# A change to a kernel

A Trainium2 kernel in Tile for eight cores. Each change is traced through the code before it is run; then its result is given, and at the end why.

## The inputs

From the reference program:

~~~python
kernel_name = 'mk_conv_seq_d1_conv_nhwc512_4b5a4b'
_drawn_inputs = setup_float32
def setup_float32(seed: int = 0):
    np.random.seed(seed)
    _w = jnp.asarray
    def _rec_inputs():
        import jax
        import jax.numpy as jnp
        _gk = jax.random.key(0)
        x = 7.22e-05 + 1 * jax.random.normal(jax.random.fold_in(_gk, 1), (8, 32, 64, 512), jnp.float32)
        return x
    x = _rec_inputs()
    def _L0_conv_setup():
        import jax, jax.numpy as jnp
        import numpy as np
        IN_DIM = 512
        REDUCED = IN_DIM // 8
        B, C, H, W = (8, 32, 64, IN_DIM)
        key = jax.random.key(0)
        ks = jax.random.split(key, 9)
        s_in = 1.0 / np.sqrt(IN_DIM)
        inp = {'x': jax.random.normal(ks[0], (B, C, H, W), dtype=jnp.float32), 'wq': jax.random.uniform(ks[1], (IN_DIM, REDUCED), jnp.float32, -s_in, s_in), 'bq': jax.random.uniform(ks[2], (REDUCED,), jnp.float32, -s_in, s_in), 'wk': jax.random.uniform(ks[3], (IN_DIM, REDUCED), jnp.float32, -s_in, s_in), 'bk': jax.random.uniform(ks[4], (REDUCED,), jnp.float32, -s_in, s_in), 'wv': jax.random.uniform(ks[5], (IN_DIM, IN_DIM), jnp.float32, -s_in, s_in), 'bv': jax.random.uniform(ks[6], (IN_DIM,), jnp.float32, -s_in, s_in), 'wo': jax.random.uniform(ks[7], (IN_DIM, IN_DIM), jnp.float32, -s_in, s_in), 'bo': jax.random.uniform(ks[8], (IN_DIM,), jnp.float32, -s_in, s_in)}
        return inp
    _L0_conv_all = _L0_conv_setup()
    _L0_conv_in = {k: v for k, v in _L0_conv_all.items() if k in ('wq', 'bq', 'wk', 'bk', 'wv', 'bv', 'wo', 'bo', )}
    del _L0_conv_all
    return {
        "x": x,
        "L0_conv_wq": _L0_conv_in["wq"],
        "L0_conv_bq": _L0_conv_in["bq"],
        "L0_conv_wk": _L0_conv_in["wk"],
        "L0_conv_bk": _L0_conv_in["bk"],
        "L0_conv_wv": _L0_conv_in["wv"],
        "L0_conv_bv": _L0_conv_in["bv"],
        "L0_conv_wo": _L0_conv_in["wo"],
        "L0_conv_bo": _L0_conv_in["bo"],
    }
def setup_float32(seed=0):
    import zlib
    import numpy as np
    out = dict(_drawn_inputs(seed))
    spreads = {}
    factors = {'L0_conv_bq': 7.045, 'L0_conv_bk': 8.0, 'L0_conv_bv': 3.793}
    for name, (base, spread) in spreads.items():
        noise = np.random.default_rng([zlib.crc32(name.encode()), seed]).standard_normal(out[name].shape)
        drawn = base * np.exp(spread * noise) if base else spread * noise
        out[name] = jnp.asarray(drawn.astype(out[name].dtype))
    for name, factor in factors.items():
        out[name] = (out[name] * factor).astype(out[name].dtype)
    return out
def setup_inputs():
    return {k: jnp.asarray(v).astype(jnp.bfloat16) for k, v in setup_float32(0).items()}
~~~

## The kernel

This version passes the check below.

~~~python
from concourse import bass, mybir
from concourse.libnrt import (
    PhysicalAddress,
    get_dma_mask_from_physical,
    logical_to_physical_core_id,
)
from concourse.kernels.custom_comms.operand import DstId, remote_transfer
from concourse.masks import make_identity
BF = mybir.dt.bfloat16
F32 = mybir.dt.float32
ACT = mybir.ActivationFunctionType
ALU = mybir.AluOpType
AX = mybir.AxisListType
CORES = ("core_a", "core_b", "hbm")
GROUP = [list(range(8))]
P = 128
NT = 16
D = 512
DRAM_ROUNDS = 5
SAFE_SQ = 3844.0
NEAR, FAR = (1, 4), (4, 8)
PIECES = {t: [(0, 256), (256, 256)] for t in range(16)}
ROUNDS = [(t, 0, D, (1, 8)) for t in range(13)]
ROUNDS += [(t, c0, n, (1, 8)) for t in (13, 14, 15) for c0, n in PIECES[t]][:-1]
ROUNDS += [(15, 256, 256, NEAR), (15, 256, 256, FAR)]
def input_shard_spec():
    return {
        "x": (CORES, None, None, None),
        "L0_conv_wv": (CORES, None),
    }
def kernel(tc, ins, outs):
    nc = tc.nc
    x = ins["x"].rearrange("o c h w -> (o c h) w").rearrange("(p t) d -> p t d", t=NT)
    wv, bv = ins["L0_conv_wv"], ins["L0_conv_bv"]
    wq, bq = ins["L0_conv_wq"], ins["L0_conv_bq"]
    wk, bk = ins["L0_conv_wk"], ins["L0_conv_bk"]
    wo, bo = ins["L0_conv_wo"], ins["L0_conv_bo"]
    out = outs[0].rearrange("b c h w -> b (c h) w").rearrange("b (p t) w -> p b t w", t=NT)
    with (
        tc.sbuf_pool(name="keep", bufs=1) as keep,
        tc.sbuf_pool(name="exp", bufs=2) as expool,
        tc.tile_pool(name="dland", bufs=1, space=bass.MemoryType.DRAM) as dpool,
        tc.sbuf_pool(name="small", bufs=4) as small,
    ):
        land = [
            keep.tile([P, b - a, n], BF, name=f"land{i}")
            if i >= DRAM_ROUNDS
            else dpool.tile([b - a, P, n], BF, name=f"land{i}")
            for i, (_, _, n, (a, b)) in enumerate(ROUNDS)
        ]
        W = keep.tile([P, 4, D], BF, name="W")
        with tc.collective(
            replica_groups=GROUP,
            shared_outs=[W[:], *(l[:] for l in land)],
            sems=1 + len(ROUNDS),
        ) as cc:
            body(tc, nc, cc, keep, expool, small, land, W, x, wv, bv, wq, bq, wk, bk, wo, bo, out)
def body(tc, nc, cc, keep, expool, small, land, W, x, wv, bv, wq, bq, wk, bk, wo, bo, out):
    xs = keep.tile([P, NT, D], BF, name="xs")
    xT = keep.tile([P, 4, NT * P], BF, name="xT")
    qk = keep.tile([P, NT * P], BF, name="qk")
    kq = keep.tile([P, NT * P], BF, name="kq")
    V = keep.tile([P, NT, 513], BF, name="V")
    wqk = keep.tile([P, 4, P], BF, name="wqk")
    wos = keep.tile([P, 4, D], BF, name="wos")
    wvb = keep.tile([65, D], BF, name="wvb")
    wvT = keep.tile([P, 4, 65], BF, name="wvT")
    bqkf = keep.tile([P, 1], F32, name="bqkf")
    bos = keep.tile([65, D], BF, name="bos")
    ones = keep.tile([65, P], BF, name="ones")
    bb = keep.tile([P, D], F32, name="bb")
    Wr = keep.tile([65, D], BF, name="Wr")
    ident = keep.tile([P, P], BF, name="ident")
    zero = keep.tile([P, D], BF, name="zero")
    sq = keep.tile([P, NT * P], BF, name="sq")
    sel = keep.tile([P, 2], BF, name="sel")
    nmax = keep.tile([P, 2], BF, name="nmax")
    bound = keep.tile([1, 4], F32, name="bound")
    flag = keep.tile([1, 1], mybir.dt.int32, name="flag")
    nc.vector.memset(zero[:], 0.0)
    nc.vector.memset(ident[:], 0.0)
    make_identity(nc, ident[:], nomemset=True)
    nc.sync.dma_start(out=xs[:, 0:2, :], in_=x[:, 0:2, :])
    nc.scalar.dma_start(out=xs[:, 2:4, :], in_=x[:, 2:4, :])
    nc.gpsimd.dma_start(out=bqkf[0:64, :], in_=bq[:].rearrange("(d o) -> d o", o=1))
    nc.gpsimd.dma_start(out=bqkf[64:128, :], in_=bk[:].rearrange("(d o) -> d o", o=1))
    nc.gpsimd.dma_start(out=bos[64:65, :], in_=bo[:].rearrange("(o d) -> o d", o=1))
    nc.sync.dma_start(out=wvb[0:64, :], in_=wv[:, :])
    nc.scalar.dma_start(out=wvb[64:65, :], in_=bv[:].rearrange("(o d) -> o d", o=1))
    nc.sync.dma_start(out=wqk[:, :, 0:64], in_=wq[:, :].rearrange("(p c) r -> p c r", c=4))
    nc.scalar.dma_start(out=wqk[:, :, 64:128], in_=wk[:, :].rearrange("(p c) r -> p c r", c=4))
    nc.sync.dma_start(out=xs[:, 4:8, :], in_=x[:, 4:8, :])
    nc.scalar.dma_start(out=wos[:], in_=wo[:, :].rearrange("(c p) e -> p c e", p=P))
    nc.sync.dma_start(out=xs[:, 8:12, :], in_=x[:, 8:12, :])
    nc.sync.dma_start(out=xs[:, 12:16, :], in_=x[:, 12:16, :])
    nc.scalar.activation(bound[0:1, 2:3], zero[0:1, 0:1], ACT.Exp)
    nc.vector.memset(ones[:], 0.0)
    nc.vector.memset(ones[64:65, :], 1.0)
    nc.vector.memset(bos[0:64, :], 0.0)
    nc.vector.memset(V[:, :, 256:257], 1.0)
    nc.vector.memset(sel[:], 0.0)
    nc.vector.memset(sel[0:64, 0:1], 1.0)
    nc.vector.memset(sel[64:128, 1:2], 1.0)
    def xpose(pse, psa, c):
        sl = slice(c * D, (c + 1) * D)
        pt = [psa.tile([P, 2, 4, P], BF, name="pt", tag="a") for h in range(2)]
        for dc in range(4):
            for tl in range(4):
                nc.tensor.transpose(
                    pt[dc // 2][:, dc % 2, tl, :], xs[:, 4 * c + tl, :].rearrange("p (f c) -> p c f", c=4)[:, dc], ident[:]
                )
        for h in range(2):
            cp = nc.scalar.copy if h and c else nc.vector.tensor_copy
            cp(xT[:, 2 * h : 2 * h + 2, sl], pt[h][:].rearrange("p a b c -> p a (b c)"))
    def project(pse, psa, c):
        sl = slice(c * D, (c + 1) * D)
        pq = psa.tile([P, D], F32, name="pq", tag="a")
        for dc in range(4):
            nc.tensor.matmul(pq[:], wqk[:, dc, :], xT[:, dc, sl], start=dc == 0, stop=dc == 3)
        nc.vector.tensor_scalar(qk[:, sl], pq[:], bqkf[:, 0:1], None, op0=ALU.add)
        nc.vector.tensor_copy(kq[0:64, sl], qk[64:128, sl])
        nc.vector.tensor_copy(kq[64:128, sl], qk[0:64, sl])
        nc.gpsimd.tensor_tensor(sq[:, sl], qk[:, sl], qk[:, sl], ALU.mult)
    def wshard_t(pse, psa):
        pt = pse.tile([P, 4, 66], BF, name="ptw", tag="e")
        for m in range(4):
            nc.tensor.transpose(pt[:, m, 0:65], wvb[:, m * P : (m + 1) * P], ident[0:65, 0:65])
        nc.vector.tensor_copy(wvT[:], pt[:, :, 0:65])
    def wshard_mm(pse, psa):
        pw = pse.tile([65, D], F32, name="pw", tag="e")
        for m in range(4):
            nc.tensor.matmul(pw[:], wvT[:, m, :], wos[:, m, :], start=m == 0, stop=m == 3)
        nc.scalar.copy(Wr[:], pw[:])
        inc = cc.remote_dma_broadcast_einops(
            W[:], Wr[0:64, :], remote_sem=cc.sems[0], repeat="R (p c) f -> S (R p) c f", sizes={"c": 4}
        )
        cc.wait_inc(cc.sems[0], inc, acquire=[W[:]])
    def bias_rows(pse, psa):
        pb = pse.tile([P, D], F32, name="pb", tag="e")
        nc.tensor.matmul(pb[:], ones[:], Wr[:], start=True, stop=False)
        nc.tensor.matmul(pb[:], ones[:], bos[:], start=False, stop=True)
        nc.vector.tensor_copy(bb[:], pb[:])
    def norms(pse, psa):
        pn = psa.tile([P, NT, 2], F32, name="pn", tag="a")
        for t in range(NT):
            nc.tensor.matmul(pn[:, t, :], sq[:, t * P : (t + 1) * P], sel[:], start=True, stop=True)
        nc.vector.reduce_max(nmax[:], pn[:].rearrange("p t s -> p s t"), axis=AX.X)
    def check(pse, psa):
        pr = psa.tile([1, 2, P], F32, name="pr", tag="a")
        for s in range(2):
            nc.tensor.matmul(pr[:, s, :], nmax[:, s : s + 1], ident[:], start=True, stop=True)
        nc.vector.reduce_max(bound[:, 0:2], pr[:], axis=AX.X)
        nc.vector.tensor_tensor(bound[:, 2:3], bound[:, 0:1], bound[:, 1:2], ALU.mult)
        nc.vector.tensor_scalar(flag[:], bound[:, 2:3], SAFE_SQ, None, op0=ALU.is_le)
    def exact(pse, psa, scratch):
        prob = scratch[:, 0:2].rearrange("p a b c -> p (a b c)")
        probT = scratch[:, 2:4].rearrange("p a b c -> p (a b c)").rearrange("p (k q) -> p k q", q=P)
        with tc.For_i(0, NT) as t:
            ts = bass.ds(t * P, P)
            xt = xs[:, bass.ds(t, 1), :].rearrange("p o f -> p (o f)")
            mx = small.tile([P, 3], F32, name="mx")
            rec = small.tile([P, 1], F32, name="rec")
            pes = []
            for h in range(2):
                pe = pse.tile([P, 2, D], F32, name="pes", tag="e")
                pes.append(pe)
                for i in range(2):
                    ks = slice((2 * h + i) * D, (2 * h + i + 1) * D)
                    nc.tensor.matmul(pe[:, i, :], qk[0:64, ts], kq[0:64, ks], start=True, stop=True)
                nc.vector.reduce_max(mx[:, h : h + 1], pe[:].rearrange("p a b -> p (a b)"), axis=AX.X)
            nc.vector.tensor_tensor(mx[:, 2:3], mx[:, 0:1], mx[:, 1:2], ALU.max)
            nc.vector.tensor_scalar(mx[:, 2:3], mx[:, 2:3], -1.0, None, op0=ALU.mult)
            for h in range(2):
                nc.scalar.activation(
                    prob[:, 2 * h * D : 2 * (h + 1) * D], pes[h][:].rearrange("p a b -> p (a b)"), ACT.Exp, bias=mx[:, 2:3]
                )
            for h in range(2):
                pt = psa.tile([P, 8, P], BF, name="ptx", tag="a")
                for k in range(8):
                    nc.tensor.transpose(pt[:, k, :], prob[:, (8 * h + k) * P : (8 * h + k + 1) * P], ident[:])
                nc.vector.tensor_copy(probT[:, 8 * h : 8 * h + 8], pt[:])
            pv = [psa.tile([P, D], F32, name="pvx", tag="a") for h in range(2)]
            for k in range(NT):
                for h in range(2):
                    n = 257 - h
                    nc.tensor.matmul(
                        pv[h][:, 0:n], probT[:, k, :], V[:, k, 257 * h : 257 * h + n], start=k == 0, stop=k == NT - 1
                    )
            nc.vector.reciprocal(rec[:], pv[0][:, 256:257])
            for h in range(2):
                cs = slice(256 * h, 256 * h + 256)
                nc.vector.scalar_tensor_tensor(
                    xt[:, cs], pv[h][:, 0:256], rec[:, 0:1], xt[:, cs], op0=ALU.mult, op1=ALU.add
                )
        nc.gpsimd.memset(V[:, :, 0:256], 0.0)
        nc.gpsimd.memset(V[:, :, 257:513], 0.0)
        nc.gpsimd.memset(qk[:], 0.0)
        nc.gpsimd.memset(kq[:], 0.0)
        nc.gpsimd.memset(ex[0][:], 1.0)
    ex = {}
    def energy(pse, psa, j, kp):
        if j >= 4:
            return
        if j not in ex:
            ex[j] = expool.tile([P, 8, 2, D], BF, name="ex", tag="ex")
        pe = pse.tile([P, 2, D], F32, name="pe", tag="e")
        js = slice(j * D, (j + 1) * D)
        a, b = slice(2 * kp * P, (2 * kp + 1) * P), slice((2 * kp + 1) * P, (2 * kp + 2) * P)
        nc.tensor.matmul(pe[:, 0, :], kq[0:64, a], qk[0:64, js], start=True, stop=True)
        nc.tensor.matmul(pe[:, 1, :], qk[64:128, b], kq[64:128, js], start=True, stop=True)
        nc.scalar.activation(ex[j][:, kp], pe[:], ACT.Exp)
    def vproj(pse, psa, t):
        pv = psa.tile([P, D], F32, name="pv", tag="a")
        for dc in range(4):
            nc.tensor.matmul(pv[:], xT[:, dc, t * P : (t + 1) * P], W[:, dc, :], start=dc == 0, stop=dc == 3)
        nc.vector.tensor_tensor(V[:, t, 0:256], pv[:, 0:256], bb[:, 0:256], ALU.add)
        nc.vector.tensor_tensor(V[:, t, 257:513], pv[:, 256:512], bb[:, 256:512], ALU.add)
    rec = {}
    def attn(pse, psa, t, c0, n):
        j, tl = divmod(t, 4)
        pv = psa.tile([P, D], F32, name="po", tag="a")
        v0, w = (0, n + 1) if c0 == 0 else (c0 + 1, n)
        for k in range(16):
            lhs = ex[j][:, k // 2, k % 2, tl * P : (tl + 1) * P]
            nc.tensor.matmul(pv[:, 0:w], lhs, V[:, k, v0 : v0 + w], start=k == 0, stop=k == 15)
        if c0 == 0:
            rec[t] = small.tile([P, 1], F32, name="rec")
            nc.vector.reciprocal(rec[t][:], pv[:, 256:257])
        cs = slice(c0, c0 + n)
        nc.vector.scalar_tensor_tensor(xs[:, t, cs], pv[:, 0:n], rec[t][:, 0:1], xs[:, t, cs], op0=ALU.mult, op1=ALU.add)
        for i, (rt, r0, rn, _) in enumerate(ROUNDS):
            if rt == t and r0 + rn == c0 + n:
                send(i)
    def send(i):
        t, c0, n, (first, last) = ROUNDS[i]
        cs = slice(c0, c0 + n)
        arrive = sum(16 if r < 4 else 8 for r in range(first, last))
        own = nc.scalar if t >= 13 else nc.sync
        engines = [mybir.EngineType.Pool, mybir.EngineType.SP] + [mybir.EngineType.Activation] * (t >= 13)
        for arm in tc.SwitchCoreId(engines, n=512):
            rank = arm.logical % 8
            if rank == 0:
                if first == 1:
                    own.dma_start(out=out[:, 0, t, cs], in_=xs[:, t, cs])
                cc.wait_inc(cc.sems[1 + i], arrive, acquire=[land[i][:]])
                src = land[i][:] if i >= DRAM_ROUNDS else land[i][:].rearrange("b p f -> p b f")
                nc.sync.dma_start(out=out[:, first:last, t, cs], in_=src)
            elif first <= rank < last:
                dst = PhysicalAddress.from_phys(
                    logical_to_physical_core_id(arm.logical - rank, arm.node_id_4, trn_type="TRN2"), node_id=arm.node_id_4
                )
                mask = get_dma_mask_from_physical(arm.pa.phys, dst.phys)
                assert bin(mask).count("1") == (16 if rank < 4 else 8), (arm, mask)
                cc.remote_dma(
                    land[i][:, rank - first, :] if i >= DRAM_ROUNDS else land[i][rank - first],
                    xs[:, t, cs],
                    remote_sem=cc.sems[1 + i],
                    pid=dst.pnc,
                    routing_id=dst.rid,
                    dma_engine_mask=mask,
                )
    with tc.manual_schedule(engines={mybir.EngineType.PE}):
        with tc.psum_pool(name="pe", bufs=2) as pse, tc.psum_pool(name="pa", bufs=4) as psa:
            for i in range(6):
                warm = psa.tile([P, D], F32, name="warm", tag="a")
                nc.tensor.matmul(warm[:], zero[:, 0:P], zero[:], start=True, stop=True)
            xpose(pse, psa, 0)
            wshard_t(pse, psa)
            project(pse, psa, 0)
            xpose(pse, psa, 1)
            wshard_mm(pse, psa)
            project(pse, psa, 1)
            xpose(pse, psa, 2)
            energy(pse, psa, 0, 0)
            energy(pse, psa, 0, 1)
            project(pse, psa, 2)
            xpose(pse, psa, 3)
            bias_rows(pse, psa)
            project(pse, psa, 3)
            for t in range(NT):
                vproj(pse, psa, t)
                if t in (4, 9, 15):
                    kp = {4: 2, 9: 4, 15: 6}[t]
                    energy(pse, psa, 0, kp)
                    energy(pse, psa, 0, kp + 1)
                if t == 3:
                    norms(pse, psa)
                if t == 7:
                    check(pse, psa)
            safe = nc.values_load(flag[0:1, 0:1], min_val=0, max_val=1)
            ex[1] = expool.tile([P, 8, 2, D], BF, name="ex", tag="ex")
            with tc.If(safe == 0):
                exact(pse, psa, ex[1])
        with (
            tc.psum_pool(name="pe2", bufs=3, reuse_waits="tile") as pse,
            tc.psum_pool(name="pa2", bufs=2, reuse_waits="tile") as psa,
        ):
            pairs = [(j, kp) for j in range(1, 4) for kp in range(8)]
            g = 0
            for t in range(NT):
                for c0, n in PIECES[t]:
                    if g % 3 == 1:
                        for j, kp in pairs[g - 1 : g + 2]:
                            energy(pse, psa, j, kp)
                    attn(pse, psa, t, c0, n)
                    g += 1
~~~

## The check

Each version is built for the chip and then run in the instruction-level simulator with its race detector on. The run must end, and the outputs must be finite and agree with the reference within bounds. A version can fail by a data race, a semaphore race, a deadlock, NaN or inf, wrong values, a read of memory that it has not written, or a refusal by the build. The simulator fills memory that was never written with NaN and refuses most reads of bytes that still belong to an earlier tile. Tile gives a tile its slot at its first write; tiles of one tag take their slots in the order in which the code first writes them, while other ready work may be reordered; a deadlock over slots is found when the kernel is built. The race detector takes semaphore waits and drains, with what follows from them, as order. Queue order serves between TensorE's matmuls and transposes, except in the row-tile case below; on another engine it does not order a compute instruction's write after an earlier compute instruction's read, whatever the distance. It also counts as data races, when nothing orders them, two engines on one PSUM bank and 32-partition quadrant, reads included; two matmuls from different row tiles of one tiling mode into one bank and quadrant; and two Pool instructions in which different Q7 cores both read or both write the same 16 partitions, the cores being counted from each operand's start partition. A wait on an engine's compute instruction covers its earlier compute instructions. Most reads of SBUF or PSUM bytes last written under another tensor's name are refused, padding included.

## Change 1, to the kernel above

~~~diff
--- before.py
+++ after.py
@@ -61,7 +61,7 @@
     qk = keep.tile([P, NT * P], BF, name="qk")
     kq = keep.tile([P, NT * P], BF, name="kq")
     V = keep.tile([P, NT, 513], BF, name="V")
-    wqk = keep.tile([P, 4, P], BF, name="wqk")
+    wqk = keep.tile([P, 2, 4, 64], BF, name="wqk")
     wos = keep.tile([P, 4, D], BF, name="wos")
     wvb = keep.tile([65, D], BF, name="wvb")
     wvT = keep.tile([P, 4, 65], BF, name="wvT")
@@ -87,8 +87,8 @@
     nc.gpsimd.dma_start(out=bos[64:65, :], in_=bo[:].rearrange("(o d) -> o d", o=1))
     nc.sync.dma_start(out=wvb[0:64, :], in_=wv[:, :])
     nc.scalar.dma_start(out=wvb[64:65, :], in_=bv[:].rearrange("(o d) -> o d", o=1))
-    nc.sync.dma_start(out=wqk[:, :, 0:64], in_=wq[:, :].rearrange("(p c) r -> p c r", c=4))
-    nc.scalar.dma_start(out=wqk[:, :, 64:128], in_=wk[:, :].rearrange("(p c) r -> p c r", c=4))
+    nc.sync.dma_start(out=wqk[:, 0], in_=wq[:, :].rearrange("(p c) r -> p c r", c=4))
+    nc.scalar.dma_start(out=wqk[:, 1], in_=wk[:, :].rearrange("(p c) r -> p c r", c=4))
     nc.sync.dma_start(out=xs[:, 4:8, :], in_=x[:, 4:8, :])
     nc.scalar.dma_start(out=wos[:], in_=wo[:, :].rearrange("(c p) e -> p c e", p=P))
     nc.sync.dma_start(out=xs[:, 8:12, :], in_=x[:, 8:12, :])
@@ -112,11 +112,13 @@
         for h in range(2):
             cp = nc.scalar.copy if h and c else nc.vector.tensor_copy
             cp(xT[:, 2 * h : 2 * h + 2, sl], pt[h][:].rearrange("p a b c -> p a (b c)"))
-    def project(pse, psa, c):
+    def project(pse, psa, c, between=None):
         sl = slice(c * D, (c + 1) * D)
         pq = psa.tile([P, D], F32, name="pq", tag="a")
         for dc in range(4):
-            nc.tensor.matmul(pq[:], wqk[:, dc, :], xT[:, dc, sl], start=dc == 0, stop=dc == 3)
+            if dc == 2 and between:
+                between(pse, psa)
+            nc.tensor.matmul(pq[:], wqk[:, :, dc, :], xT[:, dc, sl], start=dc == 0, stop=dc == 3)
         nc.vector.tensor_scalar(qk[:, sl], pq[:], bqkf[:, 0:1], None, op0=ALU.add)
         nc.vector.tensor_copy(kq[0:64, sl], qk[64:128, sl])
         nc.vector.tensor_copy(kq[64:128, sl], qk[0:64, sl])
@@ -265,16 +267,15 @@
                 warm = psa.tile([P, D], F32, name="warm", tag="a")
                 nc.tensor.matmul(warm[:], zero[:, 0:P], zero[:], start=True, stop=True)
             xpose(pse, psa, 0)
-            wshard_t(pse, psa)
-            project(pse, psa, 0)
+            project(pse, psa, 0, wshard_t)
             xpose(pse, psa, 1)
             wshard_mm(pse, psa)
             project(pse, psa, 1)
             xpose(pse, psa, 2)
+            project(pse, psa, 2)
+            xpose(pse, psa, 3)
             energy(pse, psa, 0, 0)
             energy(pse, psa, 0, 1)
-            project(pse, psa, 2)
-            xpose(pse, psa, 3)
             bias_rows(pse, psa)
             project(pse, psa, 3)
             for t in range(NT):
~~~

### Trace

1. The hunks in order.
 - `wqk` goes from `[P, 4, P]` to `[P, 2, 4, 64]` in BF. Both take 512 elements, 1024 B per partition, in pool `keep`.
 - The two weight loads write `wqk[:, 0]` and `wqk[:, 1]`, each `[P, 4, 64]`, from SP and ACT.
 - `project` gains `between=None`, called at `dc == 2`. Its stationary operand becomes `wqk[:, :, dc, :]`, shape `[P, 2, 64]`.
 - The PE sequence passes `wshard_t` into `project(pse, psa, 0, wshard_t)` in place of a call before it. `energy(0,0)` and `energy(0,1)` move from before `project(2)` to after `xpose(3)`. Tags `e` and `a` are touched.

2. Are the loads correct in shape and coverage? `wq` is `[512, 64]`, and `"(p c) r -> p c r"` with c=4 gives `[128, 4, 64]`. `wqk[:, 0]` has the same shape, at elements 0 to 255 of the partition, and `wqk[:, 1]` covers 256 to 511. Together they fill all 512 elements. Both sides are now one run of 512 B per partition, partitions stay in dim 0, and no cast occurs, so SP and ACT queues are legal. No byte of the tile stays unwritten.

3. Does the stationary operand present the same columns? Element (s, dc, r) sits at 256s + 64dc + r. For dc=0, s=0 gives 0..63 and s=1 gives 256..319. For dc=2 the runs are 128..191 and 384..447; for dc=3 they are 192..255 and 448..511. Flattened, column m = 64s + r, so columns 0..63 are `wq` and 64..127 are `wk`, at contraction rows 4p + dc. `xpose` takes `"p (f c) -> p c f"` at `[:, dc]`, so `xT[f, dc]` holds feature 4f + dc. Rows agree on both operands. `bqkf[0:64]` is `bq` and `bqkf[64:128]` is `bk`, matching output partitions 0..63 and 64..127.

4. Is a stationary pattern with two free dims legal? The pattern is partitions, then [256, 2], then [1, 64], 128 columns in all. The Trainium skill, on the SBUF page, describes an operand as one start address with step/count pairs up to four dims, and reports a stationary TensorE operand measured with a further dim. Dim 0 still steps one row, and 256 fits the 16-bit step. The end of the last run, 511, stays inside the row. The output is 128 partitions by 512 fp32, one bank.

 A doubt remains over fast weight load. The tensor-engine page says it splits 128 weights into four chunks of 32 with one step between chunks. Here the chunks start at 0, 32, 256 and 288, which is not uniform. The skill does not say whether codegen then declines fast load or refuses the operand. The printed lines show no refusal, so this stays as residual risk for H.

5. Does calling `wshard_t` inside an open accumulation group spoil `pq`? On PE, for c=0, the sequence is: matmul dc=0 with start, matmul dc=1, four transposes into `ptw`, matmul dc=2, matmul dc=3 with stop. `pq` is tag `a`, 512 fp32 = 2048 B, a whole bank. `ptw` is tag `e`, whose slots are sized to `[P, 2, D]` fp32, two banks each. Two `e` slots and four `a` slots give 4 + 4 = 8 banks with no sharing.

 By the PSUM page, a start clears bits only in the bank it writes, and a transpose of 2-byte elements likewise clears only its own bank. So `pq` keeps its bits set after dc=1, and dc=2 adds. The callback fires once, since `if dc == 2 and between` is true for one trip, and later `project` calls pass None.

6. Are the transposes themselves unchanged? Output `pt[:, m, 0:65]` starts at m·132 B: 0, 132, 264, 396, all multiples of 4. The count 65 is odd, so the 66th slot gets a zero; it is padding within the row and the copy reads `pt[:, :, 0:65]` only. Inputs `wvb[0:64]` and `wvb[64:65]` are loaded before, and `ident` is built earlier. The move changes when PE meets them, not what they touch.

7. Can the interleaving lock up? PE order is fixed by `manual_schedule`. When `ptw` is first written no earlier `e` tile exists, so it has a slot at once. It needs only `wvb` and `ident`, neither of which depends on `pq`. The DVE copy to `wvT` is traced before the `tensor_scalar` reading `pq`; the copy waits for the transposes, which finish without DVE help. `project(0)` needs `xT` chunk 0, copied from the two `pt` tiles by DVE before either. No cycle forms.

8. Do the moved energies find data and slots? First writes in tag `e` run `ptw`, `pw`, `pe(0,0)`, `pe(0,1)`, `pb`: the same order as before. With two slots, `pe(0,0)` follows the `wvT` copy, `pe(0,1)` follows `nc.scalar.copy(Wr[:], pw[:])`, and `pb` follows the Exp of `pe(0,0)`. Each waits on an instruction traced earlier whose inputs come from earlier PE work.

 Tag `a` order is six `warm`, then two `pt` and one `pq` per chunk; energy uses none of it, so that order is untouched. For chunk 3, `pt` waits on readers of chunks 1 and 2, namely DVE and ACT copies and the `pq` bias add, all available without the Exps.

9. Data for the energies: kp=0 reads `kq[0:64, 0:128]` and `qk[64:128, 128:256]`; kp=1 reads columns 256..511; the queries are columns 0..511. All come from `project(0)`, long before. Later calls at t=4, 9, 15 still use kp 2 to 7, and pairs 0 and 1 are still produced once each, so `ex[0]` is filled in all eight kp before `attn`. `ex[0]` is still first written ahead of `ex[1]`, so pool `exp` keeps its order and `exact` can still use `ex[1]` as scratch.

10. Is there a new PSUM conflict around the energies? The two matmuls use row tiles 0 and 64 and write `pe[:, 0, :]` and `pe[:, 1, :]`, which are 2048 B each and therefore different banks. Their new neighbours on PE are the `xpose(3)` transposes into tag `a` banks and `bias_rows` into the other `e` slot. `pb` reuses the first slot only after its Exp, a Tile wait. On ACT, the chunk-3 `xT` copy now precedes the Exps; the operands differ and nothing there waits on the Exps.

11. Cross-core parts: the broadcast in `wshard_mm` still reads `Wr` after its copy, and `cc.wait_inc(cc.sems[0], inc, acquire=[W[:]])` is untouched. `vproj(0)` is still the first reader of `W`. `wvT` is written in `project(0)` and read in `wshard_mm` after `xpose(1)`. No semaphore count alters.

12. Weighing: layout, column order, open group, slots and moved energies all agree with the code. The riskiest new access is the split stationary operand `wqk[:, :, dc, :]`; it is closed by `wqk[:, 0]` and `wqk[:, 1]` filling both halves and by the operand's step/count form. The only doubt left is a refusal over its chunking under fast load. The forecast is a pass.

Verdict before the run: it passes the check (chance of passing: 87 in 100).

### Result

The version was refused by the build.

~~~text
AssertionError: matmul: the stationary operand (lhsT) lowers to [[512, 128], [256, 2], [1, 64]], which must be a [K, M] pattern with exactly one free dimension (got 3 dims including the partition dim); slice or rearrange lhsT so its free dims merge (the compiler back end: "RHS AP can only have one free dimension")
~~~

## Why change 1 failed

Another version passed the same check. Against the failing version:

~~~diff
--- before.py
+++ after.py
@@ -61,7 +61,8 @@
     qk = keep.tile([P, NT * P], BF, name="qk")
     kq = keep.tile([P, NT * P], BF, name="kq")
     V = keep.tile([P, NT, 513], BF, name="V")
-    wqk = keep.tile([P, 2, 4, 64], BF, name="wqk")
+    wqs = keep.tile([P, 2, 4, 64], BF, name="wqs")
+    wqk = keep.tile([P, 4, 2, 64], BF, name="wqk")
     wos = keep.tile([P, 4, D], BF, name="wos")
     wvb = keep.tile([65, D], BF, name="wvb")
     wvT = keep.tile([P, 4, 65], BF, name="wvT")
@@ -87,8 +88,8 @@
     nc.gpsimd.dma_start(out=bos[64:65, :], in_=bo[:].rearrange("(o d) -> o d", o=1))
     nc.sync.dma_start(out=wvb[0:64, :], in_=wv[:, :])
     nc.scalar.dma_start(out=wvb[64:65, :], in_=bv[:].rearrange("(o d) -> o d", o=1))
-    nc.sync.dma_start(out=wqk[:, 0], in_=wq[:, :].rearrange("(p c) r -> p c r", c=4))
-    nc.scalar.dma_start(out=wqk[:, 1], in_=wk[:, :].rearrange("(p c) r -> p c r", c=4))
+    nc.sync.dma_start(out=wqs[:, 0], in_=wq[:, :].rearrange("(p c) r -> p c r", c=4))
+    nc.scalar.dma_start(out=wqs[:, 1], in_=wk[:, :].rearrange("(p c) r -> p c r", c=4))
     nc.sync.dma_start(out=xs[:, 4:8, :], in_=x[:, 4:8, :])
     nc.scalar.dma_start(out=wos[:], in_=wo[:, :].rearrange("(c p) e -> p c e", p=P))
     nc.sync.dma_start(out=xs[:, 8:12, :], in_=x[:, 8:12, :])
@@ -101,6 +102,7 @@
     nc.vector.memset(sel[:], 0.0)
     nc.vector.memset(sel[0:64, 0:1], 1.0)
     nc.vector.memset(sel[64:128, 1:2], 1.0)
+    nc.vector.tensor_copy(wqk[:].rearrange("p c a r -> p a c r"), wqs[:])
     def xpose(pse, psa, c):
         sl = slice(c * D, (c + 1) * D)
         pt = [psa.tile([P, 2, 4, P], BF, name="pt", tag="a") for h in range(2)]
@@ -118,7 +120,7 @@
         for dc in range(4):
             if dc == 2 and between:
                 between(pse, psa)
-            nc.tensor.matmul(pq[:], wqk[:, :, dc, :], xT[:, dc, sl], start=dc == 0, stop=dc == 3)
+            nc.tensor.matmul(pq[:], wqk[:, dc].rearrange("p a r -> p (a r)"), xT[:, dc, sl], start=dc == 0, stop=dc == 3)
         nc.vector.tensor_scalar(qk[:, sl], pq[:], bqkf[:, 0:1], None, op0=ALU.add)
         nc.vector.tensor_copy(kq[0:64, sl], qk[64:128, sl])
         nc.vector.tensor_copy(kq[64:128, sl], qk[0:64, sl])
~~~

The changed line `nc.tensor.matmul(pq[:], wqk[:, :, dc, :], xT[:, dc, sl], ...)` slices the middle of a `[P, 2, 4, 64]` tile. The `2` axis steps 4·64 = 256 elements, while one run of the last axis covers only 64. Since 64 ≠ 256, the two axes cannot merge, and the operand lowers to `[[512, 128], [256, 2], [1, 64]]`: the partition dim and two free dims. The builder asserts that a stationary operand is a [K, M] pattern with exactly one free dimension, so it refuses at the first such matmul traced, `dc == 0` of `project(pse, psa, 0, wshard_t)`. The rule comes from the message, which quotes the compiler back end. The SBUF page states no such limit; it reports stationary reads with a later row step but does not say how many free dims those operands had, so it does not settle the matter.

Before the change `wqk[:, dc, :]` was `[[512, 128], [1, 128]]`.

The repair keeps the contiguous loads in `wqs`. The added `tensor_copy` permutes them into `wqk` of `[P, 4, 2, 64]`. In `wqk[:, dc].rearrange("p a r -> p (a r)")` the outer step is 64 and the run 64, so they merge into 128 unit-step columns. That cures the operand; it silences nothing, and the column order stays `wq`, then `wk`.

On a chip. The build refuses this version, so no program exists and nothing reaches a chip.

The trace in hindsight. Step 4 went wrong. It computed the right pattern, "partitions, then [256, 2], then [1, 64], 128 columns in all", then took the general four-dim operand form and the SBUF page's measured stationary read as leave for this matmul. What an operand encoding can hold does not show what the builder accepts for lhsT. It also closed on "The printed lines show no refusal", which is the absence of a rule.

The printed code gave a warning: every matmul lhsT of the passing kernel, such as `wqk[:, dc, :]`, `wvT[:, m, :]` and `ex[j][:, k // 2, k % 2, tl * P : (tl + 1) * P]`, has one free dim. The tensor-engine page speaks of one step between weight columns. Step 4 saw the uneven chunk starts 0, 32, 256, 288 and named a possible refusal, but tied it to fast weight load, and step 12 weighed it too low. Step 12 also repeated step 4's error when it called the split operand closed by "the operand's step/count form".

The other steps' arithmetic holds on recount. No second fault was named.

To carry over. When a re-layout changes a matmul's stationary operand, lower the slice to step and count pairs and check that its free dims merge into one: the outer step must equal the inner step times the inner count.
